# A change to a kernel

A Trainium2 kernel in raw Bass for eight cores. Each change is traced through the code before it is run; then its result is given, and at the end why.

## The inputs

From the reference program:

~~~python
kernel_name = 'mk_xattn_ffn_d2_seqx_r8_f94c9b'
~~~

The reference program's inputs, by name, type and shape, before any split over the cores:

~~~text
x: float32 [128, 64, 128]
ctx_1024: float32 [128, 64, 128]
L0_xattn_Wq: float32 [128, 512]
L0_xattn_Wk: float32 [128, 512]
L0_xattn_Wv: float32 [128, 512]
L0_xattn_Wo: float32 [512, 128]
L0_xattn_bo: float32 [128]
L0_ffn_scale: float32 [128]
L0_ffn_gate_w: float32 [16, 128]
L0_ffn_gate_b: float32 [16]
L0_ffn_mlp1_w: float32 [16, 256, 128]
L0_ffn_mlp1_b: float32 [16, 256]
L0_ffn_mlp2_w: float32 [16, 128, 128]
L0_ffn_mlp2_b: float32 [16, 128]
L1_xattn_Wq: float32 [128, 128]
L1_xattn_Wk: float32 [128, 128]
L1_xattn_Wv: float32 [128, 128]
L1_xattn_Wo: float32 [128, 128]
L1_xattn_bo: float32 [128]
L1_ffn_choice: float32 [8, 128]
L1_ffn_W1: float32 [8, 128, 512]
L1_ffn_W2: float32 [8, 512, 128]
~~~

## The kernel

This version passes the check below. Parts that the changes do not touch are left out, as marked.

~~~python
from contextlib import ExitStack
import concourse.bass as bass
from concourse import mybir
F32 = mybir.dt.float32
F32R = mybir.dt.float32r
U32 = mybir.dt.uint32
I32 = mybir.dt.int32
ALU = mybir.AluOpType
ACT = mybir.ActivationFunctionType
AX = mybir.AxisListType
CORES = 8
TILES = 2
P = 128
D = 128
SEQ = 64
TILE = 512
SUBS = TILE // P
ROWS = TILE // SEQ
H0, DH0 = 8, 64
H1, DH1 = 16, 8
HB = H1 // 2
E0, K0 = 16, 4
E1, K1, F1 = 8, 2, 512
C1 = F1 // P
BIASED = 3
BLOCKS = (TILE * K1 - P) // P + E1
SLOTS = BLOCKS * P
PER_EXPERT = TILE // P
GROUP = 4
GROUPS = -(-BLOCKS // GROUP)
RING = 6
EPS = 1e-5
ALPHA, LIMIT = 1.702, 7.0
LOW = -3.0e38
PACK = {}
# ... lines 36 to 39 left out
PACK_WIDTH = sum(w for _, w in PACK.values())
ROW_WIDTH = 2 * D + E0
def first_keys(t):
    steps = [("ctx_split", 0), ("combine", 0), ("combine", 1)] if t == 0 else []
    steps += [("ln_stats", 1), ("k0", 0), ("k0", 1), ("ln_apply", 1)]
    for j in range(2, H0):
        steps += [("k0", j)]
        if j == 3:
            steps += [("T", 1)]
        if (j, t) == (5, 0):
            steps += [("w10", 0)]
        if j >= 4:
            steps += [("v0", j - 4)]
    return steps
def first_scores(t):
    steps = []
    for j in range(SUBS + 3):
        if j < SUBS:
            steps += [("S0", j), ("exp0", j), ("v0", 4 + j)]
        if 0 <= j - 1 < SUBS:
            steps += [("norm0", j - 1)]
        if 0 <= j - 2 < SUBS:
            steps += [("PT0", j - 2)]
        if 0 <= j - 3 < SUBS:
            steps += [("PV0", j - 3)]
    return steps
def first_routes(t):
    late = [("w20", 0)] if t == 0 else []
    steps = [("res0", 0), ("ln_stats", 2)] + late + [("ln_apply", 2), ("T", 2), ("gate", 0), ("route_a", 0),
                                                     ("route_b", 0), ("route_c", 0)]
    return steps
def first_experts():
    steps = []
    for e in range(E0 + 3):
        if 0 <= e - 3:
            steps += [("acc0", e - 3)]
        if e - 3 == BIASED - 1:
            steps += [("rT", 0)]
        if e < E0:
            steps += [("h0", e)]
        if 0 <= e - 1 < E0:
            steps += [("s0", e - 1)]
        if 0 <= e - 2 < E0:
            steps += [("y0", e - 2)]
        if e - 3 == BIASED - 1:
            steps += [("rb", 0)]
    return steps
def second_keys():
    return [("k1", 0), ("v1", 0), ("v1", 1)]
def second_scores():
    steps = [("ln_stats", 3), ("ln_apply", 3), ("T", 3), ("q1", 0)]
    for j in range(SUBS + 3):
        if j < SUBS:
            steps += [("S1", j), ("exp1", j)]
        if 0 <= j - 1 < SUBS:
            steps += [("norm1", j - 1)]
        if 0 <= j - 2 < SUBS:
            steps += [("PT1", j - 2)]
        if 0 <= j - 3 < SUBS:
            steps += [("PV1", j - 3)]
    return steps
def second_routes():
    return [("oT", 0), ("wo", 0), ("res1", 0), ("ln_stats", 4), ("ln_apply", 4), ("T", 4), ("gate", 1),
            ("route_a", 1), ("route_b", 1), ("rank", 0), ("place", 0), ("scatter", 0), ("route_c", 1), ("share", 0)]
def second_experts():
    steps = [("fetch", b) for b in range(RING)] + [("turn", 0)]
    for b in range(BLOCKS + 2):
        if b < BLOCKS:
            steps += [("h1", b)]
        if 0 <= b - 1 < BLOCKS:
            steps += [("s1", b - 1)]
        if 0 <= b - 2:
            steps += [("y1", b - 2)]
            if b - 2 + RING < BLOCKS:
                steps += [("fetch", b - 2 + RING)]
            if (b - 2) % GROUP == GROUP - 1 or b - 2 == BLOCKS - 1:
                steps += [("put", (b - 2) // GROUP)]
        if b % GROUP == 1 and b // GROUP + 1 < GROUPS:
            steps += [("turn", b // GROUP + 1)]
    return steps + [("get", s) for s in range(SUBS)] + [("acc1", s) for s in range(SUBS)] + [("store", 0)]
def of(t, steps):
    return [(name, j, t) for name, j in steps]
def braid(x, y):
    out, n = [], 0
    for i, step in enumerate(x):
        out.append(step)
        upto = n if step[0] == "gate" else len(y) * (i + 1) // len(x)
        out += y[n:upto]
        n = upto
    return out
ATTENTION = (of(0, first_keys(0)) + of(1, [("ctx_split", 0)]) + of(0, first_scores(0))
# ... lines 131 to 134 left out
EXPERTS = [step for experts in (first_experts(), second_experts()) for t in range(TILES) for step in of(t, experts)]
BEHIND = "00000000000000000000000000000000000000000000000000000022200000000904340051100030014310000031000055300823143040324232020060311027002040000000100010100130001042322360452240143024026600"
def woven():
    steps, left = [], list(EXPERTS)
    for step, digit in zip(ATTENTION, BEHIND):
        n = int(digit, 36)
        steps += [step] + left[:n]
        left = left[n:]
    return steps + left
SCHEDULE = woven()
TURNS = [s for s in first_experts() if s[0] in ("h0", "y0")]
BLOCK_TURNS = [s for s in second_experts() if s[0] in ("turn", "h1")]
def last_of_group(b):
    return min(b - b % GROUP + GROUP, BLOCKS) - 1
def banks_of(name, j, t=0):
    if (name, j) in TURNS:
        return [5 + TURNS.index((name, j)) % 3]
    if name in ("rT", "rb"):
        return banks_of("y0", BIASED - 1)
    if name == "k0":
        return [j % 2]
    if name == "v0":
        return [2 + j % 2]
    if name == "v1":
        return [2 + j]
    if name in ("k1", "q1", "gate", "rank", "oT"):
        return [0]
    if name == "wo":
        return [1]
    if name == "T":
        return [4]
    if name == "S0":
        return [j % 2]
    if name == "PT0":
        return [2 + j % 2]
    if name == "S1":
        return [0, 1]
    if name == "PT1":
        return [2, 3]
    if name in ("PV0", "PV1"):
        return [4] if j == SUBS - 1 else []
    if name in ("turn", "h1"):
        n = BLOCK_TURNS.index((name, j))
        return [(5, 6, 3)[n % 3]] if t else [5 + n % 2]
    if name == "y1":
        return [(7, 2)[j // GROUP % 2] if t else 7] if j == last_of_group(j) else []
    return []
USES = {b: [s for s in SCHEDULE if b in banks_of(*s)] for b in range(8)}
def use(bank, name, j, t):
    return USES[bank].index((name, j, t)) + 1
ROUTE_STEPS = 8
def build_program(nc, x, ctxT, qk0, vo0, pack, rows, b20, w10T, w20T, w11, w21, out):
    with ExitStack() as ctx:
        def sb(name, shape, dt=F32):
            return ctx.enter_context(nc.sbuf_tensor(name, shape, dt))
        def sem(name):
            return ctx.enter_context(nc.semaphore(name))
        def per_tile(name, shape, dt=F32):
            return [sb(f"{name}_{t}", shape, dt) for t in range(TILES)]
        def sems(name):
            return [sem(f"{name}_{t}") for t in range(TILES)]
        A_hi = sb("A_hi", [P, H0, D], F32R)
        A_lo = sb("A_lo", [P, H0, D], F32R)
# ... lines 198 to 205 left out
        def weight(name):
            at, width = PACK[name]
            return packed[:, at:at + width]
# ... lines 209 to 212 left out
        ident = sb("ident", [P, P])
        minus_half = sb("minus_half", [P, 2, SUBS])
        ones = sb("ones", [P, P])
        earlier = sb("earlier", [P, P])
        zeros = sb("zeros", [P, D])
        above = sb("above", [P, PER_EXPERT])
        before = sb("before", [P, E1, E1 * PER_EXPERT])
        block_at = sb("block_at", [P, BLOCKS])
        row_at = sb("row_at", [P, 1])
        band = sb("band", [P, HB])
        bands = sb("bands", [P, H1])
        ctx_t = per_tile("ctx_t", [P, TILE])
        x_in = per_tile("x_in", [P, SUBS, D])
        x1 = per_tile("x1", [P, SUBS, D])
        x3 = per_tile("x3", [P, SUBS, D])
        acc = x_in
        z = per_tile("z", [P, SUBS, D])
        zT = per_tile("zT", [P, TILE])
        st = per_tile("st", [P, SUBS, 6])
        mv = per_tile("mv", [P, SUBS, 2])
        vv = per_tile("vv", [P, 2, SUBS])
        rs = per_tile("rs", [P, 2, SUBS])
# ... lines 235 to 253 left out
        over = per_tile("over", [P, E1, PER_EXPERT])
        summed = per_tile("summed", [P, E1, E1 * PER_EXPERT])
        base = per_tile("base", [P, E1])
        pos = per_tile("pos", [P, SUBS, E1])
        p8 = per_tile("p8", [P, SUBS, 8])
        slot = per_tile("slot", [P, SUBS * K1], U32)
        passed = per_tile("passed", [P, BLOCKS, E1 - 1])
        owner = per_tile("owner", [P, BLOCKS])
# ... lines 262 to 268 left out
        tz = sb("tz", [P, SUBS, D])
# ... lines 270 to 275 left out
        xT0 = sb("xT0", [P, SLOTS])
# ... lines 277 to 281 left out
        g0, s0, th1, s1 = work[:, 0:3, :], work[:, 3:6, :], work[:, 6:8, :], work[:, 8:12, :]
        raw10 = work[:, 0:4, :]
        kp_flat = kp[:, :, :].rearrange("p h n -> p (h n)")
        half = H0 * D
        a_flat = [a[:, :, :].rearrange("p h d -> p (h d)").bitcast(F32) for a in (A_hi, A_lo)]
        xb = [[a_flat[P * b // half][:, P * b % half:P * b % half + P] for b in range(BLOCKS)],
              [kp_flat[:, P * b:P * b + P] for b in range(BLOCKS)]]
        xb_group = [[a_flat[TILE * g // half][:, TILE * g % half:TILE * g % half + TILE] for g in range(GROUPS)],
                    [kp_flat[:, TILE * g:TILE * g + TILE] for g in range(GROUPS)]]
        xT = [xT0[:, :], kp_flat[:, SLOTS:2 * SLOTS]]
        y_rows = xT
        picked = [v[:, 0:SUBS * K1 * D] for v in xT]
        slots_in = [nc.dram_tensor(f"slots_in_{t}", [SLOTS, D], F32, kind="Internal").ap() for t in range(TILES)]
        w12 = nc.dram_tensor("w12", [P * E1, 2 * F1], F32, kind="Internal").ap()
        slots_out = [nc.dram_tensor(f"slots_out_{t}", [SLOTS, D], F32, kind="Internal").ap() for t in range(TILES)]
        ps01 = ctx.enter_context(nc.psum_tensor("ps01", [P, 2, TILE], F32))
        ps23 = ctx.enter_context(nc.psum_tensor("ps23", [P, 2, TILE], F32))
        ps4 = ctx.enter_context(nc.psum_tensor("ps4", [P, TILE], F32))
        ps56 = ctx.enter_context(nc.psum_tensor("ps56", [P, 2, TILE], F32))
        ps7 = ctx.enter_context(nc.psum_tensor("ps7", [P, TILE], F32))
        BANK = [ps01[:, 0, :], ps01[:, 1, :], ps23[:, 0, :], ps23[:, 1, :], ps4[:, :],
                ps56[:, 0, :], ps56[:, 1, :], ps7[:, :]]
        full = [sem(f"full{b}") for b in range(8)]
        free = [sem(f"free{b}") for b in range(8)]
        loaded = {n: sem(f"loaded_{n}") for n in ("qk0", "vo0", "pack", "rows", "b20", "w10", "w20")}
        x_loaded, ctx_loaded, stored = sems("x_loaded"), sems("ctx_loaded"), sem("stored")
        pool_drained = sem("pool_drained")
        waited_apart = sem("waited_apart")
        consts = sem("consts")
        prep_products = sem("prep_products")
# ... lines 312 to 315 left out
        zeroed = sem("zeroed")
# ... lines 317 to 321 left out
        scattered = sems("scattered")
        block_loaded = [[sem(f"block_loaded_{t}_{g}") for g in range(GROUPS)] for t in range(TILES)]
        fetched = [sem(f"fetched_{i}") for i in range(RING)]
        y1_done = sem("y1_done")
        share_step = sems("share_step")
        put_done = sems("put_done")
        get_done = [[sem(f"get_done_{t}_{s}") for s in range(SUBS)] for t in range(TILES)]
        acc_step = sems("acc_step")
        banding = sem("banding")
        bn_done = sems("bn_done")
        var_ready = sems("var_ready")
        rstd_ready = sems("rstd_ready")
        z_ready = sems("z_ready")
        z2_ready = sems("z2_ready")
# ... lines 336 to 351 left out
        th1_ready = sems("th1_ready")
        def wait_full(eng, b, name, j, t):
            eng.wait_ge(full[b], use(b, name, j, t))
        def wait_emptied(eng, b, name, j, t):
            eng.wait_ge(free[b], use(b, name, j, t))
        def wait_free(eng, b, name, j, t):
            if use(b, name, j, t) > 1:
                eng.wait_ge(free[b], use(b, name, j, t) - 1)
        def wait_y1_done(eng, n):
            t, j = n // BLOCKS, n % BLOCKS
            if j == last_of_group(j):
                wait_full(eng, banks_of("y1", j, t)[0], "y1", j, t)
            else:
                eng.wait_ge(y1_done, (BLOCKS - GROUPS) * t + j - j // GROUP + 1)
        def wait_apart(eng, s, value):
            eng.wait_ge(s, value)
            eng.sem_inc(waited_apart, 1)
        def probabilities(eng, j, t):
            e = ex0[:, j, :].rearrange("p (h m) -> p h m", h=H0)
            eng.wait_ge(inv_done[t], j + 1)
            eng.tensor_tensor(e, e, ri[t][:, j, :].unsqueeze(2).to_broadcast([P, H0, SEQ]),
                              ALU.mult).then_inc(prob_ready[t], 1)
        block = ctx.enter_context(nc.Block())
        @block.sync
        def _(sp):
            sp.dma_start(ex[:, 0, :], qk0).then_inc(loaded["qk0"], 16)
            sp.dma_start(ctx_t[0][:, :], ctxT[0]).then_inc(ctx_loaded[0], 16)
            sp.dma_start(x_in[0][:, :, :], x[0]).then_inc(x_loaded[0], 16)
            sp.dma_start(pt[:, 0, :], vo0).then_inc(loaded["vo0"], 16)
            sp.dma_start(rows_b[:, :], rows.broadcast_to([P, ROW_WIDTH])).then_inc(loaded["rows"], 16)
            sp.dma_start(raw10, w10T).then_inc(loaded["w10"], 16)
            sp.dma_start(ctx_t[1][:, :], ctxT[1]).then_inc(ctx_loaded[1], 16)
            sp.dma_start(x_in[1][:, :, :], x[1]).then_inc(x_loaded[1], 16)
            sp.dma_start(packed[:, :], pack).then_inc(loaded["pack"], 16)
            sp.dma_start(b2r[:, :], b20).then_inc(loaded["b20"], 16)
            sp.dma_start(w20[:, :, :], w20T).then_inc(loaded["w20"], 16)
            sp.dma_start(w12[:, 0:F1], w11.rearrange("p e f -> (p e) f")).then_inc(joined, 16)
            sp.dma_start(w12[:, F1:2 * F1].rearrange("(p e) n -> p e n", e=E1),
                         w21.rearrange("p (e c) d -> p e (c d)", c=C1)).then_inc(joined, 16)
            sp.wait_ge(consts, 1)
            for t in range(TILES):
                sp.dma_start(slots_in[t].rearrange("(b p) d -> p b d", p=P),
                             zeros[:, :].unsqueeze(1).to_broadcast([P, BLOCKS, D])).then_inc(zeroed, 16)
            for name, j, t in SCHEDULE:
                if name == "scatter":
                    sp.wait_ge(scattered[t], 16 * SUBS * K1)
                    for g in range(GROUPS):
                        n = min(GROUP, BLOCKS - GROUP * g)
                        rows_in = slots_in[t][TILE * g:TILE * g + P * n, :].rearrange("(b p) d -> p b d", p=P)
                        sp.dma_start(xb_group[t][g][:, 0:P * n].rearrange("p (b d) -> p b d", d=D),
                                     rows_in).then_inc(block_loaded[t][g], 16)
                elif name == "put":
                    b = min(GROUP * j + GROUP, BLOCKS) - 1
                    wait_emptied(sp, banks_of("y1", b, t)[0], "y1", b, t)
                    rows_out = slots_out[t][TILE * j:P * b + P, :].rearrange("(b p) d -> p b d", p=P)
                    sp.dma_start(rows_out, y_rows[t][:, TILE * j:P * b + P].rearrange("p (b d) -> p b d", d=D)
                                 ).then_inc(put_done[t], 16)
                elif name == "store":
                    sp.wait_ge(acc_step[t], SUBS * K1)
                    sp.dma_start(out[t], acc[t][:, :, :]).then_inc(stored, 16)
            sp.wait_ge(stored, 16 * TILES)
        @block.tensor
        def _(pe):
            def mm3(dst, l_hi, l_lo, r_hi, r_lo):
                pe.matmul(dst, l_hi, r_lo, start=True, stop=False)
                pe.matmul(dst, l_lo, r_hi, start=False, stop=False)
                return pe.matmul(dst, l_hi, r_hi, start=False, stop=True)
            for name, j, t in SCHEDULE:
# ... lines 420 to 431 left out
                elif name == "k0":
# ... lines 433 to 436 left out
                    wait_free(pe, b, name, j, t)
                    mm3(BANK[b], A_hi[:, j, :], A_lo[:, j, :], op_hi[:, :], op_lo[:, :]).then_inc(full[b], 1)
                elif name == "v0":
                    if j == 0:
# ... lines 441 to 445 left out
                    pe.matmul(BANK[b][0:SEQ, :], seq, Cw[:, 0, :, :], start=True, stop=True)
                    pe.matmul(BANK[b][SEQ:P, :], seq, Cw[:, 1, :, :], start=True, stop=True).then_inc(full[b], 1)
                elif name == "k1":
                    if t == 0:
                        pe.wait_ge(loaded["pack"], 16)
                    wait_free(pe, 0, name, j, t)
                    pe.matmul(BANK[0], wk1, ctx_t[t][:, :], start=True, stop=True).then_inc(full[0], 1)
                elif name == "T":
                    if t == 0 and j == 1:
                        pe.wait_ge(consts, 1)
                    pe.wait_ge(z_ready[t], j)
                    wait_free(pe, b, name, j, t)
                    src = tz if j == 2 else z[t]
                    for s in range(SUBS):
                        mm = pe.transpose(BANK[b][:, P * s:P * s + P], src[:, s, :], ident[:, :])
                    mm.then_inc(full[b], 1)
                elif name == "S0":
                    if j == 0:
                        wait_emptied(pe, 4, "T", 1, t)
                        wait_emptied(pe, 1, "k0", H0 - 1, t)
                    wait_free(pe, b, name, j, t)
                    for r in range(2):
# ... lines 468 to 477 left out
                elif name == "PV0":
                    wait_emptied(pe, 2 + j % 2, "PT0", j, t)
                    if j == 0:
                        wait_emptied(pe, banks_of("v0", ROWS - 1)[0], "v0", ROWS - 1, t)
                        wait_free(pe, 4, name, SUBS - 1, t)
                    for i in range(H0 // 2):
# ... lines 484 to 607 left out
                elif name == "turn":
                    pe.wait_ge(block_loaded[t][j], 16)
                    wait_free(pe, b, name, j, t)
                    for i in range(min(GROUP, BLOCKS - GROUP * j)):
                        mm = pe.transpose(BANK[b][:, P * i:P * i + P], xb[t][GROUP * j + i], ident[:, :])
                    mm.then_inc(full[b], 1)
                elif name == "h1":
                    if j % GROUP == 0:
                        wait_emptied(pe, banks_of("turn", j // GROUP, t)[0], "turn", j // GROUP, t)
                    n = BLOCKS * t + j
                    pe.wait_ge(fetched[n % RING], 16 * (n // RING + 1))
# ... lines 619 to 621 left out
                                       xT[t][:, P * j:P * j + P], start=True, stop=True, skip_group_check=True)
                    mm.then_inc(full[b], 1)
                elif name == "y1":
                    hb, last = banks_of("h1", j, t)[0], last_of_group(j)
                    yb = banks_of(name, last, t)[0]
                    wait_emptied(pe, hb, "h1", j, t)
                    if j % GROUP == 0:
                        wait_free(pe, yb, name, last, t)
                    n = BLOCKS * t + j
                    for c in range(C1):
                        mm = pe.matmul(BANK[yb][:, P * (j % GROUP):P * (j % GROUP) + P],
                                       s1[:, j % 4, P * c:P * c + P], w12_at[:, n % RING, F1 + D * c:F1 + D * c + D],
                                       start=(c == 0), stop=(c == C1 - 1), skip_group_check=True)
                    mm.then_inc(full[yb] if j == last else y1_done, 1)
        @block.scalar
        def _(act):
            def copy_out(b, dst, name, j, t, **how):
                wait_full(act, b, name, j, t)
                act.activation(dst, BANK[b], ACT.Copy, **how).then_inc(free[b], 1)
            for name, j, t in SCHEDULE:
                banks = banks_of(name, j, t)
# ... lines 643 to 702 left out
                elif name == "h0":
                    wait_emptied(act, b, name, j, t)
                    if j >= 3:
                        wait_full(act, banks_of("y0", j - 3)[0], "y0", j - 3, t)
                    act.activation(s0[:, j % 3, :], g0[:, j % 3, :], ACT.Tanh,
                                   scale=ALPHA / 2).then_inc(tanh_done[t], 1)
# ... lines 709 to 716 left out
                elif name == "h1":
                    if j >= 2:
                        wait_emptied(act, banks_of(name, j - 2, t)[0], name, j - 2, t)
                    wait_full(act, b, name, j, t)
                    act.activation(th1[:, j % 2, :], BANK[b], ACT.Tanh, scale=0.5).then_inc(th1_ready[t], 1)
# ... lines 722 to 725 left out
        def _(dve):
            def row_max(b, name, j, t):
                wait_full(dve, b, name, j, t)
                m = mx[t][:, j % 2, HB * b:HB * b + HB] if name == "S1" else mx0[t][:, j, :]
                dve.tensor_reduce(m, BANK[b].rearrange("p (h m) -> p h m", h=8), AX.X, ALU.max,
                                  negate=True).then_inc(max_done[t], 1)
            def layer_norm(dst, src, kind, t):
                for s in range(SUBS):
                    ins = dve.tensor_scalar(dst[:, s, :], src[:, s, :], mv[t][:, s, 0:1], rs[t][:, kind, s:s + 1],
                                            ALU.subtract, ALU.mult)
                return ins
            def part_wv1():
                dve.wait_ge(loaded["pack"], 16)
                for r in range(2):
                    pairs = wv1[:, r, :].rearrange("p (i r d) -> p i r d", r=2, d=DH1)
                    ins = dve.memset(pairs[:, :, 1 - r, :], 0.0)
                ins.then_inc(prep_v, 1)
            def mark_bands():
                dve.wait_ge(consts, 1)
                dve.tensor_reduce(bands[:, :], ident[:, :].rearrange("p (h d) -> p h d", d=DH1), AX.X,
                                  ALU.add).then_inc(banding, 1)
                dve.wait_ge(banding, 1)
                dve.tensor_tensor(band[:, :], bands[:, 0:HB], bands[:, HB:H1], ALU.add).then_inc(banding, 1)
            for name, j, t in SCHEDULE:
                banks = banks_of(name, j, t)
# ... lines 751 to 757 left out
                elif name == "v0":
                    wait_full(dve, b, name, j, t)
                    dve.tensor_copy(vp[:, j, :], BANK[b]).then_inc(free[b], 1)
                elif name == "ln_stats":
                    src = x_in[t] if j == 1 else x1[t] if j < 4 else x3[t]
# ... lines 763 to 766 left out
                    elif j == 3:
                        wait_emptied(dve, banks_of("y0", E0 - 1)[0], "y0", E0 - 1, t)
                    else:
                        wait_emptied(dve, 1, "wo", 0, t)
                    for s in range(SUBS):
                        ins = dve.bn_stats(st[t][:, s, :], src[:, s, :])
                    ins.then_inc(bn_done[t], 1)
                    wait_apart(dve, bn_done[t], 2 * j - 1)
                    for s in range(SUBS):
                        ins = dve.bn_aggr(mv[t][:, s, :], st[t][:, s, :])
                    ins.then_inc(bn_done[t], 1)
                    dve.wait_ge(bn_done[t], 2 * j)
                    var = mv[t][:, :, 1]
                    ins = dve.tensor_scalar(vv[t][:, 0, :], var, EPS, None, ALU.add)
                    if j == 2:
                        ins = dve.tensor_scalar(vv[t][:, 1, :], var, 1.0 + EPS, EPS * EPS, ALU.mult, ALU.add)
                    ins.then_inc(var_ready[t], 1)
                elif name == "ln_apply":
                    src = x_in[t] if j == 1 else x1[t] if j < 4 else x3[t]
                    if j == 2:
                        dve.wait_ge(rstd_ready[t], j)
                        layer_norm(tz, src, 1, t).then_inc(z_ready[t], 1)
                    dve.wait_ge(rstd_ready[t], j)
                    if j == 3:
                        dve.wait_ge(x1z_ready[t], 1)
                    layer_norm(z[t], src, 0, t).then_inc(z2_ready[t] if j == 2 else z_ready[t], 1)
                elif name == "ctx_split":
                    dve.wait_ge(ctx_hi_done[t], 1)
                    dve.tensor_tensor(op_lo[:, :], ctx_t[t][:, :], op_hi[:, :].bitcast(F32),
# ... lines 796 to 802 left out
                elif name == "exp1":
# ... lines 804 to 806 left out
                    dve.tensor_tensor(ex1[j % 3][:, TILE:2 * TILE].rearrange("p (h m) -> p h m", h=HB),
                                      BANK[1].rearrange("p (h m) -> p h m", h=HB),
                                      mx[t][:, j % 2, HB:H1].unsqueeze(2).to_broadcast([P, HB, SEQ]),
                                      ALU.add).then_inc(free[1], 1)
                elif name == "norm0":
                    wait_emptied(dve, j % 2, "S0", j, t)
# ... lines 813 to 815 left out
                elif name == "norm1":
                    dve.wait_ge(exp_done[t], j + 1)
                    dve.tensor_reduce(sm[t][:, j % 2, :], ex1[j % 3].rearrange("p (h m) -> p h m", h=H1),
                                      AX.X, ALU.add).then_inc(sum_done[t], 1)
                    dve.wait_ge(sum_done[t], j + 1)
                    dve.reciprocal(ri1[t][:, j, :], sm[t][:, j % 2, :]).then_inc(inv_done[t], 1)
# ... lines 822 to 926 left out
                elif name == "place":
# ... lines 928 to 957 left out
                    dve.wait_ge(place_step[t], 6)
                    dve.tensor_reduce(owner[t][:, :], passed[t][:, :, :], AX.X, ALU.add).then_inc(place_step[t], 1)
                    dve.wait_ge(place_step[t], 7)
                    dve.tensor_scalar(rows_at[t][:, :], owner[t][:, :], row_at[:, 0:1], None,
                                      ALU.add).then_inc(owner_ready[t], 1)
                elif name == "share":
                    wide = [P, K1, SUBS, E1]
# ... lines 965 to 969 left out
                    dve.scalar_tensor_tensor(out=mine[t][:, :, :, :], in0=mine[t][:, :, :, :], scalar=0.5,
                                             in1=r1[t][:, :, :].unsqueeze(1).to_broadcast(wide), op0=ALU.mult,
                                             op1=ALU.mult).then_inc(share_step[t], 1)
                    dve.wait_ge(share_step[t], 2)
                    dve.tensor_reduce(share[t][:, :, :], mine[t][:, :, :, :], AX.X,
                                      ALU.add).then_inc(share_step[t], 1)
                elif name == "turn":
                    wait_full(dve, b, name, j, t)
                    n = P * min(GROUP, BLOCKS - GROUP * j)
                    dve.tensor_copy(xT[t][:, TILE * j:TILE * j + n], BANK[b][:, 0:n]).then_inc(free[b], 1)
                elif name == "put":
                    last = min(GROUP * j + GROUP, BLOCKS) - 1
                    yb = banks_of("y1", last, t)[0]
                    wait_full(dve, yb, "y1", last, t)
                    n = P * (last + 1 - GROUP * j)
                    dve.tensor_copy(y_rows[t][:, TILE * j:TILE * j + n], BANK[yb][:, 0:n]).then_inc(free[yb], 1)
                elif name == "acc1":
                    dve.wait_ge(get_done[t][j], 16 * K1)
                    if j == 0:
                        dve.wait_ge(share_step[t], 3)
                    for k in range(K1):
                        if k:
                            dve.wait_ge(acc_step[t], K1 * j + k)
                        at = D * (K1 * j + k)
                        dve.scalar_tensor_tensor(out=acc[t][:, j, :], in0=picked[t][:, at:at + D],
                                                 scalar=share[t][:, k, j:j + 1], in1=(acc if k else x3)[t][:, j, :],
                                                 op0=ALU.mult, op1=ALU.add).then_inc(acc_step[t], 1)
                elif t == 0 and (name, j) == ("PV0", SUBS - 1):
                    mark_bands()
                    part_wv1()
        @block.gpsimd
        def _(pool):
            pool.memset(ident[:, :], 0.0)
            pool.memset(minus_half[:, :, :], -0.5)
            pool.memset(ones[:, :], 1.0)
            pool.memset(earlier[:, :], 1.0)
            pool.memset(zeros[:, :], 0.0)
            pool.memset(before[:, :, :], float(P))
            for t in range(TILES):
                for gl, mt, n, k in ((gl0[t], mt0[t], E0, K0), (gl1[t], mt1[t], E1, K1)):
# ... lines 1010 to 1019 left out
            pool.iota(above[:, :], pattern=[[P, PER_EXPERT]], base=0, channel_multiplier=0,
                      allow_small_or_imprecise_dtypes=True)
            pool.iota(block_at[:, :], pattern=[[P, BLOCKS]], base=0, channel_multiplier=0,
                      allow_small_or_imprecise_dtypes=True)
            pool.iota(row_at[:, :], pattern=[[0, 1]], base=0, channel_multiplier=E1,
                      allow_small_or_imprecise_dtypes=True)
            pool.drain().then_inc(consts, 1)
            for name, j, t in SCHEDULE:
                if name == "ln_stats":
# ... lines 1029 to 1032 left out
                    if j in (1, 3):
# ... lines 1034 to 1036 left out
                        pool.tensor_tensor(dst[:, :, :], src[:, :, :], bo.unsqueeze(1).to_broadcast([P, SUBS, D]),
                                           ALU.add).then_inc(bias_added[t], 1)
                elif name == "w10":
                    pool.wait_ge(w10_hi_done, 1)
                    pool.tensor_tensor(w10_lo[:, :, :], raw10.rearrange("p a (b i) -> p (a b) i", i=P),
                                       w10_hi[:, :, :].bitcast(F32), ALU.subtract).then_inc(w10_split, 1)
                elif name == "scatter":
                    if t == 0:
                        pool.wait_ge(zeroed, 16 * TILES)
                    pool.wait_ge(z_ready[t], 4)
                    pool.wait_ge(slot_ready[t], 1)
                    for s in range(SUBS):
                        for k in range(K1):
                            at = slot[t][:, K1 * s + k:K1 * s + k + 1]
                            pool.indirect_dma_start(out=slots_in[t], out_offset=bass.IndirectOffsetOnAxis(ap=at, axis=0),
                                                    in_=z[t][:, s, :], in_offset=None).then_inc(scattered[t], 16)
                elif name == "fetch":
                    n = BLOCKS * t + j
                    if j == 0:
# ... lines 1056 to 1060 left out
                    pool.indirect_dma_start(out=w12_at[:, n % RING, :], out_offset=None, in_=w12,
                                            in_offset=bass.IndirectOffsetOnAxis(ap=rows_at[t][:, j:j + 1], axis=0)
                                            ).then_inc(fetched[n % RING], 16)
                elif name == "get":
                    if j == 0:
                        pool.wait_ge(put_done[t], 16 * GROUPS)
                    for k in range(K1):
                        at = slot[t][:, K1 * j + k:K1 * j + k + 1]
                        to = D * (K1 * j + k)
                        pool.indirect_dma_start(out=picked[t][:, to:to + D], out_offset=None, in_=slots_out[t],
                                                in_offset=bass.IndirectOffsetOnAxis(ap=at, axis=0)
                                                ).then_inc(get_done[t][j], 16)
                elif name == "norm0" and t == 1:
                    probabilities(pool, j, t)
                elif name == "ln_apply" and j == 2:
                    pool.wait_ge(z2_ready[t], 1)
                    pool.tensor_tensor(x1[t][:, :, :], x1[t][:, :, :], z[t][:, :, :],
                                       ALU.add).then_inc(x1z_ready[t], 1)
                elif name == "s0":
                    pool.wait_ge(th0_ready[t], j + 1)
                    pool.tensor_tensor(s0[:, j % 3, :], s0[:, j % 3, :], g0[:, j % 3, :],
                                       ALU.mult).then_inc(s0_ready[t], 1)
def kernel(**inputs):
    import numpy as _np
    from concourse.bass_utils import run_bass_kernel_spmd as _run
    v = {k: _np.asarray(a) for k, a in inputs.items()}
    B, S, Dm = v["x"].shape
    T = B * S // TILE
    def in_halves(w):
        return w.reshape(2, H0 // 2, DH0, Dm).transpose(0, 2, 1, 3).reshape(2 * DH0, H0 // 2 * Dm)
    def by_parity(w):
        return w.reshape(H0 // 2, 2, DH0, Dm).transpose(1, 2, 0, 3).reshape(2 * DH0, H0 // 2 * Dm)
# ... lines 1093 to 1113 left out
    args = {name: nc.dram_tensor(name, a.shape, mybir.dt.from_np(a.dtype), kind="ExternalInput").ap()
            for name, a in maps[0].items()}
    out = nc.dram_tensor("out", [per_core, P, SUBS, Dm], F32, kind="ExternalOutput").ap()
# ... lines 1117 to 1120 left out
~~~

## The check

Each version is built for the chip and then run in the instruction-level simulator with its race detector on. The run must end, and the outputs must be finite and agree with the reference within bounds. A version can fail by a data race, a semaphore race, a deadlock, NaN or inf, wrong values, a read of memory that it has not written, or a refusal by the build. The simulator fills memory that was never written with NaN and refuses most reads of bytes that still belong to an earlier tile.

## Change 1, to the kernel above

~~~diff
--- before.py
+++ after.py
@@ -29,6 +29,9 @@
 GROUP = 4
 GROUPS = -(-BLOCKS // GROUP)
 RING = 6
+PARTS = [(GROUP * g, min(GROUP, BLOCKS - GROUP * g)) for g in range(GROUPS - 1)]
+PARTS += [(GROUP * (GROUPS - 1), BLOCKS - GROUP * (GROUPS - 1) - 1), (BLOCKS - 1, 1)]
+SPARE = TILE * K1
 EPS = 1e-5
 ALPHA, LIMIT = 1.702, 7.0
 LOW = -3.0e38
@@ -112,11 +115,15 @@
             steps += [("y1", b - 2)]
             if b - 2 + RING < BLOCKS:
                 steps += [("fetch", b - 2 + RING)]
-            if (b - 2) % GROUP == GROUP - 1 or b - 2 == BLOCKS - 1:
-                steps += [("put", (b - 2) // GROUP)]
+            for n, (first, size) in enumerate(PARTS):
+                if first + size == b - 1:
+                    steps += [("put", n), ("send", n)]
         if b % GROUP == 1 and b // GROUP + 1 < GROUPS:
             steps += [("turn", b // GROUP + 1)]
-    return steps + [("get", s) for s in range(SUBS)] + [("acc1", s) for s in range(SUBS)] + [("store", 0)]
+        if b == GROUP - 1:
+            steps += [("ids", 0)]
+    return steps + [("back", 0), ("back", 1), ("acc1", 0), ("acc1", 1), ("store", 0), ("acc1", 2), ("acc1", 3),
+                    ("store", 1)]
 def of(t, steps):
     return [(name, j, t) for name, j in steps]
 def braid(x, y):
@@ -144,8 +151,11 @@
 SCHEDULE = woven()
 TURNS = [s for s in first_experts() if s[0] in ("h0", "y0")]
 BLOCK_TURNS = [s for s in second_experts() if s[0] in ("turn", "h1")]
-def last_of_group(b):
-    return min(b - b % GROUP + GROUP, BLOCKS) - 1
+def part_of(b):
+    return next(n for n, (first, size) in enumerate(PARTS) if first <= b < first + size)
+def last_of_part(b):
+    first, size = PARTS[part_of(b)]
+    return first + size - 1
 def banks_of(name, j, t=0):
     if (name, j) in TURNS:
         return [5 + TURNS.index((name, j)) % 3]
@@ -177,7 +187,7 @@
         n = BLOCK_TURNS.index((name, j))
         return [(5, 6, 3)[n % 3]] if t else [5 + n % 2]
     if name == "y1":
-        return [(7, 2)[j // GROUP % 2] if t else 7] if j == last_of_group(j) else []
+        return [(7, 2)[part_of(j) % 2] if t else 7] if j == last_of_part(j) else []
     return []
 USES = {b: [s for s in SCHEDULE if b in banks_of(*s)] for b in range(8)}
 def use(bank, name, j, t):
@@ -214,11 +224,12 @@
         minus_half = sb("minus_half", [P, 2, SUBS])
         ones = sb("ones", [P, P])
         earlier = sb("earlier", [P, P])
-        zeros = sb("zeros", [P, D])
+        blank = sb("blank", [P, D + 2])
         above = sb("above", [P, PER_EXPERT])
         before = sb("before", [P, E1, E1 * PER_EXPERT])
         block_at = sb("block_at", [P, BLOCKS])
         row_at = sb("row_at", [P, 1])
+        own = sb("own", [P, BLOCKS])
         band = sb("band", [P, HB])
         bands = sb("bands", [P, H1])
         ctx_t = per_tile("ctx_t", [P, TILE])
@@ -227,6 +238,9 @@
         x3 = per_tile("x3", [P, SUBS, D])
         acc = x_in
         z = per_tile("z", [P, SUBS, D])
+        zx = per_tile("zx", [P, SUBS, D + 1 + 8])
+        xb0 = sb("xb0", [P, BLOCKS, D + 2])
+        ids = per_tile("ids", [P, BLOCKS], U32)
         zT = per_tile("zT", [P, TILE])
         st = per_tile("st", [P, SUBS, 6])
         mv = per_tile("mv", [P, SUBS, 2])
@@ -255,7 +269,9 @@
         summed = per_tile("summed", [P, E1, E1 * PER_EXPERT])
         base = per_tile("base", [P, E1])
         pos = per_tile("pos", [P, SUBS, E1])
-        p8 = per_tile("p8", [P, SUBS, 8])
+        p8 = [v[:, :, D + 1:D + 9] for v in zx]
+        second = per_tile("second", [P, BLOCKS])
+        spare = per_tile("spare", [P, BLOCKS])
         slot = per_tile("slot", [P, SUBS * K1], U32)
         passed = per_tile("passed", [P, BLOCKS, E1 - 1])
         owner = per_tile("owner", [P, BLOCKS])
@@ -282,18 +298,13 @@
         g0, s0, th1, s1 = work[:, 0:3, :], work[:, 3:6, :], work[:, 6:8, :], work[:, 8:12, :]
         raw10 = work[:, 0:4, :]
         kp_flat = kp[:, :, :].rearrange("p h n -> p (h n)")
-        half = H0 * D
-        a_flat = [a[:, :, :].rearrange("p h d -> p (h d)").bitcast(F32) for a in (A_hi, A_lo)]
-        xb = [[a_flat[P * b // half][:, P * b % half:P * b % half + P] for b in range(BLOCKS)],
-              [kp_flat[:, P * b:P * b + P] for b in range(BLOCKS)]]
-        xb_group = [[a_flat[TILE * g // half][:, TILE * g % half:TILE * g % half + TILE] for g in range(GROUPS)],
-                    [kp_flat[:, TILE * g:TILE * g + TILE] for g in range(GROUPS)]]
-        xT = [xT0[:, :], kp_flat[:, SLOTS:2 * SLOTS]]
+        xb = [xb0, kp_flat[:, 0:BLOCKS * (D + 2)].rearrange("p (b d) -> p b d", d=D + 2)]
+        xT = [xT0[:, :], kp_flat[:, H0 * TILE - SLOTS:H0 * TILE]]
         y_rows = xT
         picked = [v[:, 0:SUBS * K1 * D] for v in xT]
-        slots_in = [nc.dram_tensor(f"slots_in_{t}", [SLOTS, D], F32, kind="Internal").ap() for t in range(TILES)]
+        slots_in = [nc.dram_tensor(f"slots_in_{t}", [SLOTS, D + 2], F32, kind="Internal").ap() for t in range(TILES)]
         w12 = nc.dram_tensor("w12", [P * E1, 2 * F1], F32, kind="Internal").ap()
-        slots_out = [nc.dram_tensor(f"slots_out_{t}", [SLOTS, D], F32, kind="Internal").ap() for t in range(TILES)]
+        y_tok = [nc.dram_tensor(f"y_tok_{t}", [SPARE + SLOTS, D], F32, kind="Internal").ap() for t in range(TILES)]
         ps01 = ctx.enter_context(nc.psum_tensor("ps01", [P, 2, TILE], F32))
         ps23 = ctx.enter_context(nc.psum_tensor("ps23", [P, 2, TILE], F32))
         ps4 = ctx.enter_context(nc.psum_tensor("ps4", [P, TILE], F32))
@@ -324,8 +335,9 @@
         fetched = [sem(f"fetched_{i}") for i in range(RING)]
         y1_done = sem("y1_done")
         share_step = sems("share_step")
-        put_done = sems("put_done")
-        get_done = [[sem(f"get_done_{t}_{s}") for s in range(SUBS)] for t in range(TILES)]
+        marked = sems("marked")
+        sent = sems("sent")
+        back_done = [[sem(f"back_done_{t}_{h}") for h in range(2)] for t in range(TILES)]
         acc_step = sems("acc_step")
         banding = sem("banding")
         bn_done = sems("bn_done")
@@ -359,10 +371,10 @@
                 eng.wait_ge(free[b], use(b, name, j, t) - 1)
         def wait_y1_done(eng, n):
             t, j = n // BLOCKS, n % BLOCKS
-            if j == last_of_group(j):
+            if j == last_of_part(j):
                 wait_full(eng, banks_of("y1", j, t)[0], "y1", j, t)
             else:
-                eng.wait_ge(y1_done, (BLOCKS - GROUPS) * t + j - j // GROUP + 1)
+                eng.wait_ge(y1_done, (BLOCKS - len(PARTS)) * t + j - part_of(j) + 1)
         def wait_apart(eng, s, value):
             eng.wait_ge(s, value)
             eng.sem_inc(waited_apart, 1)
@@ -391,25 +403,25 @@
             sp.wait_ge(consts, 1)
             for t in range(TILES):
                 sp.dma_start(slots_in[t].rearrange("(b p) d -> p b d", p=P),
-                             zeros[:, :].unsqueeze(1).to_broadcast([P, BLOCKS, D])).then_inc(zeroed, 16)
+                             blank[:, :].unsqueeze(1).to_broadcast([P, BLOCKS, D + 2])).then_inc(zeroed, 16)
             for name, j, t in SCHEDULE:
                 if name == "scatter":
                     sp.wait_ge(scattered[t], 16 * SUBS * K1)
                     for g in range(GROUPS):
                         n = min(GROUP, BLOCKS - GROUP * g)
                         rows_in = slots_in[t][TILE * g:TILE * g + P * n, :].rearrange("(b p) d -> p b d", p=P)
-                        sp.dma_start(xb_group[t][g][:, 0:P * n].rearrange("p (b d) -> p b d", d=D),
-                                     rows_in).then_inc(block_loaded[t][g], 16)
-                elif name == "put":
-                    b = min(GROUP * j + GROUP, BLOCKS) - 1
-                    wait_emptied(sp, banks_of("y1", b, t)[0], "y1", b, t)
-                    rows_out = slots_out[t][TILE * j:P * b + P, :].rearrange("(b p) d -> p b d", p=P)
-                    sp.dma_start(rows_out, y_rows[t][:, TILE * j:P * b + P].rearrange("p (b d) -> p b d", d=D)
-                                 ).then_inc(put_done[t], 16)
+                        sp.dma_start(xb[t][:, GROUP * g:GROUP * g + n, :], rows_in).then_inc(block_loaded[t][g], 16)
+                elif name == "back":
+                    if j == 0:
+                        sp.wait_ge(sent[t], 16 * BLOCKS)
+                    half = y_tok[t][TILE * j:TILE * j + TILE, :].rearrange("(s p k) d -> p s (k d)", p=P, k=K1)
+                    sp.dma_start(picked[t][:, TILE * j:TILE * j + TILE].rearrange("p (s n) -> p s n", s=SUBS // 2),
+                                 half).then_inc(back_done[t][j], 16)
                 elif name == "store":
-                    sp.wait_ge(acc_step[t], SUBS * K1)
-                    sp.dma_start(out[t], acc[t][:, :, :]).then_inc(stored, 16)
-            sp.wait_ge(stored, 16 * TILES)
+                    sp.wait_ge(acc_step[t], SUBS // 2 * K1 * (j + 1))
+                    half = slice(SUBS // 2 * j, SUBS // 2 * j + SUBS // 2)
+                    sp.dma_start(out[t][:, half, :], acc[t][:, half, :]).then_inc(stored, 16)
+            sp.wait_ge(stored, 32 * TILES)
         @block.tensor
         def _(pe):
             def mm3(dst, l_hi, l_lo, r_hi, r_lo):
@@ -455,9 +467,9 @@
                         pe.wait_ge(consts, 1)
                     pe.wait_ge(z_ready[t], j)
                     wait_free(pe, b, name, j, t)
-                    src = tz if j == 2 else z[t]
-                    for s in range(SUBS):
-                        mm = pe.transpose(BANK[b][:, P * s:P * s + P], src[:, s, :], ident[:, :])
+                    src = tz if j == 2 else zx[t] if j == 4 else z[t]
+                    for s in range(SUBS):
+                        mm = pe.transpose(BANK[b][:, P * s:P * s + P], src[:, s, 0:D], ident[:, :])
                     mm.then_inc(full[b], 1)
                 elif name == "S0":
                     if j == 0:
@@ -609,7 +621,7 @@
                     pe.wait_ge(block_loaded[t][j], 16)
                     wait_free(pe, b, name, j, t)
                     for i in range(min(GROUP, BLOCKS - GROUP * j)):
-                        mm = pe.transpose(BANK[b][:, P * i:P * i + P], xb[t][GROUP * j + i], ident[:, :])
+                        mm = pe.transpose(BANK[b][:, P * i:P * i + P], xb[t][:, GROUP * j + i, 0:D], ident[:, :])
                     mm.then_inc(full[b], 1)
                 elif name == "h1":
                     if j % GROUP == 0:
@@ -622,14 +634,15 @@
                                        xT[t][:, P * j:P * j + P], start=True, stop=True, skip_group_check=True)
                     mm.then_inc(full[b], 1)
                 elif name == "y1":
-                    hb, last = banks_of("h1", j, t)[0], last_of_group(j)
+                    hb, last = banks_of("h1", j, t)[0], last_of_part(j)
+                    first = PARTS[part_of(j)][0]
                     yb = banks_of(name, last, t)[0]
                     wait_emptied(pe, hb, "h1", j, t)
-                    if j % GROUP == 0:
+                    if j == first:
                         wait_free(pe, yb, name, last, t)
                     n = BLOCKS * t + j
                     for c in range(C1):
-                        mm = pe.matmul(BANK[yb][:, P * (j % GROUP):P * (j % GROUP) + P],
+                        mm = pe.matmul(BANK[yb][:, P * (j - first):P * (j - first) + P],
                                        s1[:, j % 4, P * c:P * c + P], w12_at[:, n % RING, F1 + D * c:F1 + D * c + D],
                                        start=(c == 0), stop=(c == C1 - 1), skip_group_check=True)
                     mm.then_inc(full[yb] if j == last else y1_done, 1)
@@ -731,7 +744,7 @@
                                   negate=True).then_inc(max_done[t], 1)
             def layer_norm(dst, src, kind, t):
                 for s in range(SUBS):
-                    ins = dve.tensor_scalar(dst[:, s, :], src[:, s, :], mv[t][:, s, 0:1], rs[t][:, kind, s:s + 1],
+                    ins = dve.tensor_scalar(dst[:, s, 0:D], src[:, s, :], mv[t][:, s, 0:1], rs[t][:, kind, s:s + 1],
                                             ALU.subtract, ALU.mult)
                 return ins
             def part_wv1():
@@ -789,7 +802,7 @@
                     dve.wait_ge(rstd_ready[t], j)
                     if j == 3:
                         dve.wait_ge(x1z_ready[t], 1)
-                    layer_norm(z[t], src, 0, t).then_inc(z2_ready[t] if j == 2 else z_ready[t], 1)
+                    layer_norm(zx[t] if j == 4 else z[t], src, 0, t).then_inc(z2_ready[t] if j == 2 else z_ready[t], 1)
                 elif name == "ctx_split":
                     dve.wait_ge(ctx_hi_done[t], 1)
                     dve.tensor_tensor(op_lo[:, :], ctx_t[t][:, :], op_hi[:, :].bitcast(F32),
@@ -978,13 +991,23 @@
                     n = P * min(GROUP, BLOCKS - GROUP * j)
                     dve.tensor_copy(xT[t][:, TILE * j:TILE * j + n], BANK[b][:, 0:n]).then_inc(free[b], 1)
                 elif name == "put":
-                    last = min(GROUP * j + GROUP, BLOCKS) - 1
-                    yb = banks_of("y1", last, t)[0]
-                    wait_full(dve, yb, "y1", last, t)
-                    n = P * (last + 1 - GROUP * j)
-                    dve.tensor_copy(y_rows[t][:, TILE * j:TILE * j + n], BANK[yb][:, 0:n]).then_inc(free[yb], 1)
+                    first, n = PARTS[j]
+                    yb = banks_of("y1", first + n - 1, t)[0]
+                    wait_full(dve, yb, "y1", first + n - 1, t)
+                    dve.tensor_copy(y_rows[t][:, P * first:P * first + P * n],
+                                    BANK[yb][:, 0:P * n]).then_inc(free[yb], 1)
+                elif name == "ids":
+                    for g in range(GROUPS):
+                        dve.wait_ge(block_loaded[t][g], 16)
+                    dve.tensor_tensor(second[t][:, :], xb[t][:, :, D + 1], own[:, :], ALU.is_gt).then_inc(marked[t], 1)
+                    dve.scalar_tensor_tensor(out=spare[t][:, :], in0=xb[t][:, :, D + 1], scalar=0.0, in1=own[:, :],
+                                             op0=ALU.is_equal, op1=ALU.mult).then_inc(marked[t], 1)
+                    dve.wait_ge(marked[t], 2)
+                    dve.tensor_tensor(second[t][:, :], second[t][:, :], spare[t][:, :], ALU.add).then_inc(marked[t], 1)
+                    dve.wait_ge(marked[t], 3)
+                    dve.tensor_tensor(ids[t][:, :], xb[t][:, :, D], second[t][:, :], ALU.add).then_inc(marked[t], 1)
                 elif name == "acc1":
-                    dve.wait_ge(get_done[t][j], 16 * K1)
+                    dve.wait_ge(back_done[t][j // 2], 16)
                     if j == 0:
                         dve.wait_ge(share_step[t], 3)
                     for k in range(K1):
@@ -1003,7 +1026,9 @@
             pool.memset(minus_half[:, :, :], -0.5)
             pool.memset(ones[:, :], 1.0)
             pool.memset(earlier[:, :], 1.0)
-            pool.memset(zeros[:, :], 0.0)
+            pool.memset(blank[:, 0:D], 0.0)
+            pool.memset(blank[:, D:D + 1], float(SPARE - 1))
+            pool.memset(blank[:, D + 1:D + 2], 0.0)
             pool.memset(before[:, :, :], float(P))
             for t in range(TILES):
                 for gl, mt, n, k in ((gl0[t], mt0[t], E0, K0), (gl1[t], mt1[t], E1, K1)):
@@ -1020,6 +1045,11 @@
             pool.iota(above[:, :], pattern=[[P, PER_EXPERT]], base=0, channel_multiplier=0,
                       allow_small_or_imprecise_dtypes=True)
             pool.iota(block_at[:, :], pattern=[[P, BLOCKS]], base=0, channel_multiplier=0,
+                      allow_small_or_imprecise_dtypes=True)
+            for t in range(TILES):
+                pool.iota(zx[t][:, :, D], pattern=[[K1 * P, SUBS]], base=0, channel_multiplier=K1,
+                          allow_small_or_imprecise_dtypes=True)
+            pool.iota(own[:, :], pattern=[[P, BLOCKS]], base=1, channel_multiplier=1,
                       allow_small_or_imprecise_dtypes=True)
             pool.iota(row_at[:, :], pattern=[[0, 1]], base=0, channel_multiplier=E1,
                       allow_small_or_imprecise_dtypes=True)
@@ -1049,7 +1079,7 @@
                         for k in range(K1):
                             at = slot[t][:, K1 * s + k:K1 * s + k + 1]
                             pool.indirect_dma_start(out=slots_in[t], out_offset=bass.IndirectOffsetOnAxis(ap=at, axis=0),
-                                                    in_=z[t][:, s, :], in_offset=None).then_inc(scattered[t], 16)
+                                                    in_=zx[t][:, s, 0:D + 2], in_offset=None).then_inc(scattered[t], 16)
                 elif name == "fetch":
                     n = BLOCKS * t + j
                     if j == 0:
@@ -1061,15 +1091,17 @@
                     pool.indirect_dma_start(out=w12_at[:, n % RING, :], out_offset=None, in_=w12,
                                             in_offset=bass.IndirectOffsetOnAxis(ap=rows_at[t][:, j:j + 1], axis=0)
                                             ).then_inc(fetched[n % RING], 16)
-                elif name == "get":
+                elif name == "send":
+                    first, n = PARTS[j]
                     if j == 0:
-                        pool.wait_ge(put_done[t], 16 * GROUPS)
-                    for k in range(K1):
-                        at = slot[t][:, K1 * j + k:K1 * j + k + 1]
-                        to = D * (K1 * j + k)
-                        pool.indirect_dma_start(out=picked[t][:, to:to + D], out_offset=None, in_=slots_out[t],
-                                                in_offset=bass.IndirectOffsetOnAxis(ap=at, axis=0)
-                                                ).then_inc(get_done[t][j], 16)
+                        pool.wait_ge(marked[t], 4)
+                    yb = banks_of("y1", first + n - 1, t)[0]
+                    wait_emptied(pool, yb, "y1", first + n - 1, t)
+                    for b in range(first, first + n):
+                        at = ids[t][:, b:b + 1]
+                        pool.indirect_dma_start(out=y_tok[t], out_offset=bass.IndirectOffsetOnAxis(ap=at, axis=0),
+                                                in_=y_rows[t][:, P * b:P * b + P],
+                                                in_offset=None).then_inc(sent[t], 16)
                 elif name == "norm0" and t == 1:
                     probabilities(pool, j, t)
                 elif name == "ln_apply" and j == 2:
~~~

### Trace

1. Hunks in order.
   - Constants: PARTS and SPARE.
   - Step lists: "send", "ids", "back"; "get" gone; two stores.
   - `last_of_group` becomes `part_of`/`last_of_part`, and the y1 bank follows the part.
   - SBUF: `zeros` becomes `blank` [P,130]; `own`, `zx`, `xb0`, `ids`, `second`, `spare` are new; `p8` becomes a view of `zx`; xb leaves A_hi/A_lo; xT[1] moves.
   - DRAM: slots_in rows become 130 wide; y_tok replaces slots_out.
   - Semaphores: marked, sent, back_done replace put_done, get_done.
   - SP: blank fill, xb loads, back, half stores.
   - PE: T 4 reads zx; turn reads columns 0:D of the new xb, still by group; y1 is indexed by part.
   - DVE: layer norm 4 goes to zx; put by part; ids; acc1 wait.
   - Pool: memsets, iotas, scatter of 130 columns, send.

2. Constants. BLOCKS = 896//128 + 8 = 15, SLOTS = 1920, GROUPS = 4. PARTS = (0,4),(4,4),(8,4),(12,2),(14,1). The put test `first + size == b - 1` fires at b = 5, 9, 13, 15, 16, just after y1 of 3, 7, 11, 13, 14. All 15 blocks are covered.

3. Does the fixed BEHIND string misplace the changed steps? Its digits sum to about 206. The first experts take 2 × 66 = 132, so about 74 steps of tile 0's second list are woven. That list has 75 steps up to the last send, then 8 more. Added steps only push later ones back, so nothing moves ahead of its producers in tile 0's routes. "back" of tile 0 falls after all of ATTENTION, so SP has already passed scatter of tile 1. USES is computed from the same SCHEDULE, so bank counts follow.

4. y1_done counts. Non-last blocks are 0,1,2,4,5,6,8,9,10,12, ten per tile. For j = 12: 12 - 3 + 1 = 10. For j = 4: 4 - 1 + 1 = 4. Tile 1 adds 15 - 5 = 10. Blocks 13 and 14 go through `full`. PE increments with `full[yb] if j == last else y1_done`. The counts agree.

5. PSUM. Tile 0 uses bank 7 for every part. At j = 12 `wait_free` requires put 2; at j = 14 it requires put 3, which stands earlier in the schedule. Columns are `P * (j - first)`: block 13 takes 128:256 and block 14 takes 0:128. Tile 1 uses 7,2,7,2,7. Each put reads after `wait_full` and frees once. No engine pair meets on a bank without a count between them.

6. Row marking. own[p,b] = 1 + p + 128b, or slot + 1. zx column 128 = 256s + 2p, twice the token number. Scatter sends `zx[t][:, s, 0:D + 2]`, so column 129 is p8's first entry, the larger position. In the first slot p8[0] equals own and second = 0; in the second slot p8[0] is greater and second = 1. This needs p8 to be slot + 1; the place lines are left out, and the blank value 0 and own's base of 1 fit that. The row is 2·token + k.

7. Blank rows: 1023 in column D, 0 in D+1. is_gt gives 0, spare gives own, ids = 1023 + (1..1920) = 1024..2943. y_tok has 2944 rows, so the last index is in range. Indices are unique within a DMA, as the Trainium skill's DMA page demands of a scatter, and unique across DMAs too. Rows 0..1023 are all written, one per token and k.

8. First writes. blank, own and the zx id column are written on Pool before `pool.drain().then_inc(consts, 1)`. SP waits consts before the fill. DVE waits consts in `mark_bands` at PV0 of tile 0, before ln_apply 4 and ids. Pool's scatter waits z_ready 4 and slot_ready from DVE, which comes behind that wait, so its own iota is ordered with the DMA read. p8 precedes slot_ready, since slot derives from it.

9. The DVE ids chain: two independent ops raise marked to 2; the wait for 2 precedes the add; the wait for 3 precedes ids; Pool waits 4. This meets the vector page's demand for a semaphore on a same-engine read after write. All four block_loaded waits precede the reads of xb. Operands are SBUF, all starting at partition 0, with U32 output as slot already has.

10. Send against put: does Pool read y_rows too early? `wait_emptied(pool, yb, ...)` waits for DVE's copy of that part. put 0 overwrites xT blocks 0..3 after y1 3, whose h1 reads are finished; h1 4 reads elsewhere. Pool blocked at a send waits only on earlier schedule steps, so no cycle appears.

11. back overwrites picked, the first 1024 columns of xT. `sp.wait_ge(sent[t], 16 * BLOCKS)` = 240, the sum of 15 DMAs, so only all of them complete can meet it. That covers the reads of y_rows and the writes of y_tok, although indirect DMAs complete in any order. The half is 512 rows = 2·128·2, giving [P,2,256] against a [P,2,256] destination; `at = D * (K1 * j + k)` matches.

12. acc1 0 and 1 wait back_done 0, acc1 2 and 3 wait back_done 1, each 16 from one DMA. Stores wait acc_step 4 and 8 and touch disjoint halves. `stored` totals 4 × 16 = 64 = 32·TILES.

13. Aliases. xb[1] takes kp columns 0:1950, xT[1] takes 2176:4096: disjoint. Columns 3840:4096 are new territory within kp; DVE writes them after block_loaded of tile 1, which follows scatter, long behind tile 1's S0 reads. A later hidden user of kp cannot be checked, but none is suggested. xb0 has its own bytes.

14. Removed waits: SP's wait before put and Pool's put_done go with slots_out. Pool's send now carries the emptied wait, and the sent wait replaces put_done. Hidden uses of `zeros` or `last_of_group` cannot be seen.

15. Space. Growth: xb0 7800, zx 4384 less 256 for p8, blank 8, own 60, and ids, second, spare 120 each: about 12.4 KB per partition. The total cannot be formed because many allocations are left out. This remains the main open risk, as buffers are large (work 24 KiB, kp 16 KiB). Semaphores fall by two.

16. Weighing. No fault was followed to a failure. The riskiest new access is the back DMA into picked, over bytes the sends read, closed by `sp.wait_ge(sent[t], 16 * BLOCKS)`. The remaining doubts are SBUF space and the unprinted place code. The forecast is that the version should pass.

Verdict before the run: it passes the check (chance of passing: 77 in 100).

### Result

The version passed the check.

## Why change 1 passed

A near version failed with a data race:

~~~text
RaceCondition: Single-core race (core 0)
WRITE(y_tok_0) without proper synchronization with prior op WRITE(y_tok_0) that updates sent_0 to 16, but this WRITE only waited on sent_0 >= 0. Both are SDMA packets (numbered per (queue, engine) ring, over the whole run, in the order their producers registered them): prior is packets on SWDGE queue 0 (qPoolDynamic) engines 8,9,10,11,12,13,14,15 (#18 on engine 0); current is packets on SWDGE queue 0 (qPoolDynamic) engines 8,9,10,11,12,13,14,15 (#19 on engine 0): the two DMAs spray these bytes over their engines differently (or the simulator does not know which engine moves which byte of one o [cut]
[cut]
~~~

From that version to this one:

~~~diff
--- before.py
+++ after.py
@@ -272,4 +272,5 @@
         p8 = [v[:, :, D + 1:D + 9] for v in zx]
         second = per_tile("second", [P, BLOCKS])
+        spare = per_tile("spare", [P, BLOCKS])
         slot = per_tile("slot", [P, SUBS * K1], U32)
         passed = per_tile("passed", [P, BLOCKS, E1 - 1])
@@ -304,5 +305,5 @@
         slots_in = [nc.dram_tensor(f"slots_in_{t}", [SLOTS, D + 2], F32, kind="Internal").ap() for t in range(TILES)]
         w12 = nc.dram_tensor("w12", [P * E1, 2 * F1], F32, kind="Internal").ap()
-        y_tok = [nc.dram_tensor(f"y_tok_{t}", [SPARE + 1, D], F32, kind="Internal").ap() for t in range(TILES)]
+        y_tok = [nc.dram_tensor(f"y_tok_{t}", [SPARE + SLOTS, D], F32, kind="Internal").ap() for t in range(TILES)]
         ps01 = ctx.enter_context(nc.psum_tensor("ps01", [P, 2, TILE], F32))
         ps23 = ctx.enter_context(nc.psum_tensor("ps23", [P, 2, TILE], F32))
@@ -1000,5 +1001,9 @@
                         dve.wait_ge(block_loaded[t][g], 16)
                     dve.tensor_tensor(second[t][:, :], xb[t][:, :, D + 1], own[:, :], ALU.is_gt).then_inc(marked[t], 1)
-                    dve.wait_ge(marked[t], 1)
+                    dve.scalar_tensor_tensor(out=spare[t][:, :], in0=xb[t][:, :, D + 1], scalar=0.0, in1=own[:, :],
+                                             op0=ALU.is_equal, op1=ALU.mult).then_inc(marked[t], 1)
+                    dve.wait_ge(marked[t], 2)
+                    dve.tensor_tensor(second[t][:, :], second[t][:, :], spare[t][:, :], ALU.add).then_inc(marked[t], 1)
+                    dve.wait_ge(marked[t], 3)
                     dve.tensor_tensor(ids[t][:, :], xb[t][:, :, D], second[t][:, :], ALU.add).then_inc(marked[t], 1)
                 elif name == "acc1":
@@ -1023,5 +1028,5 @@
             pool.memset(earlier[:, :], 1.0)
             pool.memset(blank[:, 0:D], 0.0)
-            pool.memset(blank[:, D:D + 1], float(SPARE))
+            pool.memset(blank[:, D:D + 1], float(SPARE - 1))
             pool.memset(blank[:, D + 1:D + 2], 0.0)
             pool.memset(before[:, :, :], float(P))
@@ -1090,5 +1095,5 @@
                     first, n = PARTS[j]
                     if j == 0:
-                        pool.wait_ge(marked[t], 2)
+                        pool.wait_ge(marked[t], 4)
                     yb = banks_of("y1", first + n - 1, t)[0]
                     wait_emptied(pool, yb, "y1", first + n - 1, t)
~~~

The place that could most easily break is the scatter of blank slots. Sends run without waits on one another, since only SP collects `sent`, so no two may write one y_tok row. Of the 1920 slots, 1024 carry a token and 896 are blank.

In the near version every blank row carried `float(SPARE)`, 1024. With p8's column 0, `is_gt` adds 0, so all 896 named row 1024, the last of `[SPARE + 1, D]`. The message reports two WRITEs of `y_tok_0`, the prior raising `sent_0` to 16 and the current having waited only for 0. They are likely the sends of the first two blocks, meeting on that row. The cut message prints no row.

The present version holds through `op0=ALU.is_equal, op1=ALU.mult` with `own`: a blank row gets 1023 plus its slot number plus 1, so 1024 to 2943, each once, inside the 2944 rows of `[SPARE + SLOTS, D]`. Pool's wait rises to 4 to cover the two added increments.

The deciding rule is the message's: writes to the same bytes need an order. The Trainium skill's DMA page agrees: nothing orders DMAs across engines, and indices must be unique within one scatter. The run on a chip: not run.

The trace in hindsight. The forecast was right. Step 7 decided it: ids 1024 to 2943, 2944 rows, unique within a DMA and "unique across DMAs too", which is exactly what the near version lacked. Recounted: 132 + 74 = 206, 75 steps to the last send, 240 for `sent`, 64 for `stored`, and 12,356 bytes of growth all hold. Step 6 rested on the left-out place lines for p8 being slot + 1, and step 15 could not form the space total. The pass settles both for this build and these inputs, as well as step 14's doubt about hidden uses of `zeros` or `last_of_group`.

To carry over. When a gather by slot becomes a scatter by token, work out the row that each unused slot writes, and check that all rows are distinct across every unordered scatter as well as within one, and inside the tensor.
